# A change to a kernel

A Trainium2 kernel in raw Bass. Each change is traced through the code before it is run; then its result is given, and at the end why.

## The inputs

The reference program's inputs, by name, type and shape:

~~~text
x: float32 [16, 512, 384]
adj: float32 [16, 512, 512]
L0_gnn_Wq: float32 [384, 384]
L0_gnn_bq: float32 [384]
L0_gnn_Wk: float32 [384, 384]
L0_gnn_bk: float32 [384]
L0_gnn_Wv: float32 [384, 384]
L0_gnn_bv: float32 [384]
L0_gnn_beta: float32 []
L1_gnn_Wl: float32 [2, 384, 384]
L1_gnn_bl: float32 [2, 384]
L1_gnn_Ws: float32 [2, 384, 384]
L1_gnn_bs: float32 [2, 384]
L1_gnn_Wr: float32 [2, 384, 384]
L1_gnn_br: float32 [2, 384]
L1_gnn_ln_w: float32 [2, 384]
L1_gnn_ln_b: float32 [2, 384]
~~~

## The kernel

This version passes the check below.

~~~python
from contextlib import ExitStack
from math import sqrt
import concourse.bass as bass
from concourse import mybir
F32 = mybir.dt.float32
F16 = mybir.dt.float16
ALU = mybir.AluOpType
ACT = mybir.ActivationFunctionType
P = 128
B, N, D = 16, 512, 384
H = 12
HD = D // H
T = N // P
C = D // P
G = P // HD
UNITS = H * T
STEPS = UNITS // G
LAYERS = 2
PT_RING = 6
SP_RING = 3
W_SCALE = 16.0
SCORE_SCALE = 1.0 / (sqrt(HD) * W_SCALE * W_SCALE)
MASKED = -9000000000000000.0 / SCORE_SCALE
TEMPER = 1.0 / sqrt(D)
LN_EPS, CTX_EPS = 1e-5, 1e-12
BIG = 3.0e38
PACK = 16 * 3 * G
WQ, WK, WV = 0, 1, 2
BV, GAIN1, BETA1 = 0, 7, 8
SPLITS = ((0, 0), (0, 1), (1, 0))
def w_mix(layer, mat):
    return 3 + 3 * layer + mat
def b_mix(layer, mat):
    return 1 + 3 * layer + mat
PER = {"v": T, "qk": 2 * C, "h1": C, "xt": C, "gt": C, "u": LAYERS * T, "pr": LAYERS * 3 * T, "wt": LAYERS * T,
       "cx": LAYERS * T, "ot": C}
def side_work(attending, mixing, ahead, lagging=True):
    out = []
    if attending:
        out += [(0, "v", 0, 0), (1, "v", 0, 1), (3, "v", 0, 2), (5, "v", 0, 3), (6, "qk", 0, 4)]
        out += [(20, "ot", 0, 0), (36, "ot", 0, 1)]
    if lagging:
        out += [(3.5, "ot", -1, 2)]
    if mixing:
        for layer in range(LAYERS):
            s = 20 * layer
            out += [(7, "xt", -1, d) if layer == 0 else (25, "gt", -1, d) for d in range(C)]
            out += [(s + 8.5 + t, "u", -1, T * layer + t) for t in range(T)]
            out += [(s + 12 + p * 2 // 3, "pr", -1, 3 * T * layer + p) for p in range(3 * T)]
            out += [(s + 15 + t, "wt", -1, T * layer + t) for t in range(T)]
            out += [(s + 20 + t, "cx", -1, T * layer + t) for t in range(T)]
    if attending:
        out += [(8, "qk", 0, 5)]
    if ahead:
        out += [(18 + 3 * d / 4, "h1", 1, d) for d in range(C)]
        out += [(24, "qk", 1, 0), (24.5, "qk", 1, 1), (44, "qk", 1, 2), (46, "qk", 1, 3)]
    return sorted(out, key=lambda w: w[0])
def banks(work):
    table, last = {}, {}
    for r, (slot, kind, db, k) in enumerate(work):
        bank = (len(work) - 1 - r) % 3
        table[kind, db, k] = (bank, last.get(bank))
        last[bank] = (kind, db, k)
    return table, last
def build(nc, x, adj, weights, rows, cols, beta, out):
    ctx = ExitStack()
    with ctx:
        def sb(name, shape, dt=F32):
            return ctx.enter_context(nc.sbuf_tensor(name, shape, dt))
        def sem(name):
            return ctx.enter_context(nc.semaphore(name))
        w16 = sb("w16", [P, 9, C, 2, D], F16)
        q_pack = sb("q_pack", [3 * HD, H, N], F16)
        k_pack = sb("k_pack", [3 * HD, H, N], F16)
        qk_split = sb("qk_split", [P, 2, 2, N], F16)
        v_nat = sb("v_nat", [P, T, D])
        h1t = sb("h1t", [P, 2, C, N], F16)
        ht = sb("ht", [P, 2, C, N], F16)
        x_res = sb("x_res", [P, T, D])
        x2 = sb("x2", [P, T, D])
        xn = sb("xn", [P, T, D])
        maskb = sb("maskb", [P, T, N])
        mask_t = sb("mask_t", [P, N])
        adj_mix = sb("adj_mix", [P, T, N])
        sp = sb("sp", [P, SP_RING, N])
        pt = sb("pt", [P, PT_RING, N])
        u_sb = sb("u_sb", [P, T, N])
        wt = sb("wt", [P, 2, T, N], F16)
        wd = sb("wd", [P, 2, 2, T, P], F16)
        h16 = sb("h16", [P, 2, 2, T, D], F16)
        hf = sb("hf", [P, 2, D])
        hs = sb("hs", [P, T, D])
        hr = sb("hr", [P, 2, N])
        o_t = sb("o_t", [P, N])
        o_n = sb("o_n", [P, T, P])
        row_t = sb("row_t", [P, 9, D])
        col_t = sb("col_t", [P, 4, C])
        col16 = sb("col16", [P, 2, C])
        beta_t = sb("beta_t", [P, 2])
        ident = sb("ident", [P, P])
        tri = sb("tri", [P, 2, 2, P], F16)
        neg_max = sb("neg_max", [P, UNITS])
        z_att = sb("z_att", [P, UNITS])
        rz_att = sb("rz_att", [P, UNITS])
        u_stat = sb("u_stat", [P, 6, T])
        ln_st = sb("ln_st", [P, 4, T, 2, 6])
        ln_mv = sb("ln_mv", [P, 4, T, 2])
        ln_ve = sb("ln_ve", [P, 4, T])
        ln_rs = sb("ln_rs", [P, 4, T])
        minus_half = sb("minus_half", [P, T])
        ps_s = ctx.enter_context(nc.psum_tensor("ps_s", [P, 2, N], F32))
        ps_pt = ctx.enter_context(nc.psum_tensor("ps_pt", [P, 2, N], F32))
        ps_o = ctx.enter_context(nc.psum_tensor("ps_o", [P, N], F32))
        ps_side = ctx.enter_context(nc.psum_tensor("ps_side", [P, 3, N], F32))
        filled = {k: sem(f"filled_{k}") for k in PER}
        emptied = {k: sem(f"emptied_{k}") for k in PER}
        consts = sem("consts")
        w_made = sem("w_made")
        const_dma = sem("const_dma")
        rows_loaded = sem("rows_loaded")
        w_loaded = [sem(f"w_loaded{j}") for j in range(4)]
        w_hi = sem("w_hi")
        w_lo = sem("w_lo")
        scored = sem("scored")
        masked = sem("masked")
        exped = sem("exped")
        p_turned = sem("p_turned")
        pt_ready = sem("pt_ready")
        pv_done = sem("pv_done")
        o_t_ready = sem("o_t_ready")
        rz_ready = sem("rz_ready")
        x_res_ready = sem("x_res_ready")
        mask_loaded = [sem(f"mask_loaded{t}") for t in range(T)]
        mask_half = sem("mask_half")
        mask_ready = sem("mask_ready")
        x1_loaded = sem("x1_loaded")
        xr_loaded = sem("xr_loaded")
        adj_loaded = sem("adj_loaded")
        x2_saved = sem("x2_saved")
        stored = sem("stored")
        h1_hi = sem("h1_hi")
        qk_hi = sem("qk_hi")
        packed = [[sem(f"packed{w}{m}") for m in range(C)] for w in range(2)]
        xt_hi = sem("xt_hi")
        gt_hi = sem("gt_hi")
        gt_lo = sem("gt_lo")
        u_exp = sem("u_exp")
        u_weighted = sem("u_weighted")
        u_den = sem("u_den")
        u_inv = sem("u_inv")
        u_norm = sem("u_norm")
        u_diag = sem("u_diag")
        pr_hi = sem("pr_hi")
        pr_lo = sem("pr_lo")
        wt_hi = sem("wt_hi")
        wd_ready = sem("wd_ready")
        ln_stat = [sem(f"ln_stat{k}") for k in range(4)]
        ln_aggr = [sem(f"ln_aggr{k}") for k in range(4)]
        ln_eps = [sem(f"ln_eps{k}") for k in range(4)]
        ln_inv = [sem(f"ln_inv{k}") for k in range(4)]
        ln_out = [sem(f"ln_out{k}") for k in range(4)]
        fin_gain = sem("fin_gain")
        fin_pre = sem("fin_pre")
        fin = sem("fin")
        LN1, LN2, CTX0, CTX1 = range(4)
        NCONST = 4
        def later(i):
            return not isinstance(i, int) or i > 0
        def count(eng, value):
            return value if isinstance(value, int) else eng.to_reg(value)
        def nodes(t):
            return slice(P * t, P * t + P)
        def by_tile(dram, i):
            if isinstance(i, int):
                return dram[i].rearrange("(t p) d -> p t d", p=P)
            return dram[bass.ds(i, 1)].rearrange("o (t p) d -> p (o t) d", p=P)
        PRE, FIRST, SECOND, BODY, LAST, TAIL = "pre", "first", "second", "body", "last", "tail"
        WORK = {PRE: [(0, "h1", 1, d) for d in range(C)] + [(0, "qk", 1, k) for k in range(4)],
                FIRST: side_work(True, False, True, False), SECOND: side_work(True, True, True),
                BODY: side_work(True, True, True), LAST: side_work(True, True, False),
                TAIL: side_work(False, True, False)}
        BEFORE = {FIRST: PRE, SECOND: FIRST, BODY: SECOND, LAST: BODY, TAIL: LAST}
        TABLE = {k: banks(w)[0] for k, w in WORK.items()}
        ENDS = {k: banks(w)[1] for k, w in WORK.items()}
        MIXING, AHEAD = (SECOND, BODY, LAST, TAIL), (FIRST, SECOND, BODY)
        def unit(i, n):
            if n >= 0:
                return (i, n) if isinstance(i, int) and i < B or not isinstance(i, int) else None
            return (i - 1, n + UNITS) if later(i) else None
        def bank_of(phase, kind, db, k):
            return TABLE[phase][kind, db, k][0]
        def pieces(phase, slot, kinds):
            return [w for w in WORK[phase] if int(w[0]) == slot and w[1] in kinds]
        STATS_SLOTS = (39, 40, 41, 43)
        MIX_WEIGHT_SLOTS = (3, 7, 11, 15, 19, 23)
        def stage_of(j):
            return j if j < 2 else 2 + j % 2
        def turn_of(j):
            return 1 if j < 2 else j // 2
        def staged(j):
            if j < 2:
                flat = pt[:, :, :].rearrange("p r n -> p (r n)")[:, j * C * D:(j + 1) * C * D]
            else:
                flat = (u_sb, adj_mix)[j % 2][:, :, :].rearrange("p t n -> p (t n)")[:, 0:C * D]
            return flat.rearrange("p (c d) -> p c d", c=C)
        block = ctx.enter_context(nc.Block())
        @block.tensor
        def _(pe):
            def take_bank(phase, i, kind, db, k):
                bank, before = TABLE[phase][kind, db, k]
                shift = 0
                if before is None and phase in BEFORE:
                    before, shift = ENDS[BEFORE[phase]].get(bank), -1
                if before is not None:
                    bk, bdb, bidx = before
                    pe.wait_ge(emptied[bk], PER[bk] * (i + bdb + shift) + bidx + 1)
                return ps_side[:, bank, :]
            def split_product(dst, left, right, chunks):
                last = None
                terms = [(c, a, b) for c in chunks for a, b in SPLITS]
                for n, (c, a, b) in enumerate(terms):
                    last = nc.tensor.matmul(dst, left(c, a), right(c, b), start=(n == 0),
                                            stop=(n == len(terms) - 1))
                return last
            def turn(dst, src, tiles):
                for j in tiles:
                    last = nc.tensor.transpose(dst[:, nodes(j)], src(j), ident[:, :])
                return last
            def piece(phase, i, kind, db, k):
                b = i + db
                dst = take_bank(phase, i, kind, db, k)
                layer = k // (PER[kind] // LAYERS) if kind in ("u", "pr", "wt", "cx") else 0
                if kind == "v":
                    pe.wait_ge(emptied["h1"], PER["h1"] * b + C)
                    if isinstance(b, int) and b == 0:
                        pe.wait_ge(w_lo, 3)
                    last = split_product(dst[:, 0:D], lambda c, a: h1t[:, a, c, nodes(k)],
                                         lambda c, a: w16[:, WV, c, a, :], range(C))
                elif kind == "qk":
                    pe.wait_ge(emptied["h1"], PER["h1"] * b + C)
                    last = split_product(dst, lambda c, a: w16[:, WQ + k % 2, c, a, nodes(k // 2)],
                                         lambda c, a: h1t[:, a, c, :], range(C))
                elif kind in ("h1", "xt", "gt"):
                    ln = {"h1": LN1, "xt": LN2, "gt": CTX0}[kind]
                    pe.wait_ge(ln_out[ln], T * b + T)
                    last = turn(dst, lambda j: xn[:, j, nodes(k)], range(T))
                elif kind == "u":
                    if layer == 0:
                        pe.wait_ge(emptied["xt"], PER["xt"] * b + C)
                    else:
                        pe.wait_ge(gt_hi, C * b + C)
                        pe.wait_ge(gt_lo, C * b + C)
                    last = split_product(dst, lambda c, a: ht[:, a, c, nodes(k % T)], lambda c, a: ht[:, a, c, :],
                                         range(C))
                elif kind == "pr":
                    mat, t = (k % (3 * T)) // T, k % T
                    if isinstance(b, int) and b == 0:
                        pe.wait_ge(w_lo, 9)
                    last = split_product(dst[:, 0:D], lambda c, a: ht[:, a, c, nodes(t)],
                                         lambda c, a: w16[:, w_mix(layer, mat), c, a, :], range(C))
                elif kind == "wt":
                    pe.wait_ge(u_norm, PER["u"] * b + k + 1)
                    last = turn(dst, lambda j: u_sb[:, k % T, nodes(j)], range(T))
                elif kind == "cx":
                    t = k % T
                    if t == 0:
                        pe.wait_ge(emptied["wt"], PER["wt"] * b + T * (layer + 1))
                        pe.wait_ge(wd_ready, 2 * (PER["wt"] * b + T * (layer + 1)))
                        pe.wait_ge(pr_hi, 2 * LAYERS * T * b + 2 * T * (layer + 1))
                        pe.wait_ge(pr_lo, 2 * LAYERS * T * b + 2 * T * (layer + 1))
                    terms = [(side, c) for c in range(T) for side in range(2)
                             if c == t or (c > t and side == 0) or (c < t and side == 1)]
                    n = 0
                    for side, c in terms:
                        for a, bb in SPLITS:
                            lhs = wd[:, side, a, t, :] if c == t else wt[:, a, c, nodes(t)]
                            last = nc.tensor.matmul(dst[:, 0:D], lhs, h16[:, side, bb, c, :], start=(n == 0),
                                                    stop=(n == 3 * len(terms) - 1))
                            n += 1
                else:
                    pe.wait_ge(o_t_ready, C * b + k + 1)
                    last = turn(dst, lambda j: o_t[:, nodes(j)], range(T))
                last.then_inc(filled[kind], 1)
            def side(phase, i, slot):
                for _, kind, db, k in pieces(phase, slot, PER):
                    piece(phase, i, kind, db, k)
            def scores(i, n):
                m, t, g = n // 16, n // 4 % 4, n % 4
                if n % 16 == 0:
                    for w in range(2):
                        pe.wait_ge(packed[w][m], PACK * (i + 1))
                if n >= 2 or later(i):
                    pe.wait_ge(masked, UNITS * i + n - 1)
                h = G * m + g
                nc.tensor.matmul(ps_s[:, n % 2, :], q_pack[:, h, nodes(t)], k_pack[:, h, :], start=True,
                                 stop=True).then_inc(scored, 1)
            def turn_probs(i, n):
                pe.wait_ge(exped, UNITS * i + n + 1)
                if n >= 2 or later(i):
                    pe.wait_ge(pt_ready, UNITS * i + n - 1)
                turn(ps_pt[:, n % 2, :], lambda j: sp[:, n % SP_RING, nodes(j)], range(T)).then_inc(p_turned, 1)
            def values(i, k):
                m, t = k // T, k % T
                pe.wait_ge(pt_ready, UNITS * i + G * k + G)
                if k == 0:
                    pe.wait_ge(emptied["v"], PER["v"] * i + T)
                if t == 0 and (m > 0 or later(i)):
                    pe.wait_ge(o_t_ready, C * i + m)
                for c in range(T):
                    for g in range(G):
                        last = nc.tensor.matmul(ps_o[HD * g:HD * g + HD, nodes(t)],
                                                v_nat[:, c, P * m + HD * g:P * m + HD * g + HD],
                                                pt[:, (G * k + g) % PT_RING, nodes(c)], start=(c == 0),
                                                stop=(c == T - 1), tile_position=(0, HD * g))
                last.then_inc(pv_done, 1)
            def iteration(phase, i):
                for n in range(UNITS):
                    if n == 2 and unit(i, n - 6):
                        values(i - 1, STEPS - 1)
                    if unit(i, n) and n + 1 < UNITS:
                        scores(i, n + 1)
                    elif phase in AHEAD:
                        scores(i + 1, 0)
                    side(phase, i, n)
                    if n % G == 2 and n > 2 and unit(i, n - 6):
                        values(i, (n - 6) // G)
                    if unit(i, n - 1):
                        turn_probs(*unit(i, n - 1))
            pe.wait_ge(consts, NCONST)
            pe.wait_ge(w_lo, 2)
            side(PRE, -1, 0)
            scores(0, 0)
            iteration(FIRST, 0)
            iteration(SECOND, 1)
            with pe.Fori(2, B - 1) as i:
                iteration(BODY, i)
            iteration(LAST, B - 1)
            iteration(TAIL, B)
        @block.scalar
        def _(act):
            def exps(i, n):
                act.wait_ge(masked, UNITS * i + n + 1)
                nc.scalar.activation(sp[:, n % SP_RING, :], sp[:, n % SP_RING, :], ACT.Exp,
                                     bias=neg_max[:, n:n + 1], scale=-1.0,
                                     accum_out=z_att[:, n:n + 1]).then_inc(exped, 1)
            def take_probs(i, n):
                act.wait_ge(p_turned, UNITS * i + n + 1)
                if n >= PT_RING or later(i):
                    act.wait_ge(pv_done, STEPS * i + (n - PT_RING) // G + 1)
                nc.scalar.activation(pt[:, n % PT_RING, :], ps_pt[:, n % 2, :], ACT.Copy).then_inc(pt_ready, 1)
            def take_output(i, m):
                act.wait_ge(pv_done, STEPS * i + T * (m + 1))
                if m > 0 or later(i):
                    act.wait_ge(filled["ot"], C * i + m)
                nc.scalar.activation(o_t[:, :], ps_o[:, :], ACT.Copy).then_inc(o_t_ready, 1)
            def side(phase, i, slot):
                for _, kind, db, k in pieces(phase, slot, ("h1", "qk", "xt", "gt", "u", "pr", "wt")):
                    b = i + db
                    src = ps_side[:, bank_of(phase, kind, db, k), :]
                    if kind == "pr" and k % (3 * T) >= 2 * T:
                        continue
                    if kind not in ("u", "pr"):
                        act.wait_ge(filled[kind], PER[kind] * b + k + 1)
                    if kind == "h1":
                        nc.scalar.activation(h1t[:, 0, k, :], src, ACT.Relu).then_inc(h1_hi, 1)
                    elif kind == "xt":
                        nc.scalar.activation(ht[:, 0, k, :], src, ACT.Relu).then_inc(xt_hi, 1)
                    elif kind == "qk":
                        w, m = k % 2, k // 2
                        if m > 0:
                            act.wait_ge(packed[w][m - 1], PACK * (b + 1))
                        elif later(b):
                            act.wait_ge(packed[w][C - 1], PACK * b)
                        nc.scalar.activation(qk_split[:, w, 0, :], src, ACT.Identity,
                                             bias=col16[:, w, m:m + 1]).then_inc(qk_hi, 1)
                    elif kind == "gt":
                        if k > 1 or later(b):
                            act.wait_ge(gt_lo, C * b + max(k - 1, 0))
                            act.wait_ge(gt_hi, C * b + max(k - 1, 0))
                        nc.scalar.activation(hr[:, k % 2, :], src, ACT.Relu, bias=col_t[:, 3, k:k + 1],
                                             scale=col_t[:, 2, k:k + 1]).then_inc(emptied["gt"], 1)
                    elif kind == "u":
                        t = k % T
                        act.wait_ge(emptied["u"], PER["u"] * b + k + 1)
                        nc.scalar.activation(u_sb[:, t, :], u_sb[:, t, :], ACT.Exp, bias=u_stat[:, 0, t:t + 1],
                                             scale=-1.0, accum_out=u_stat[:, 1, t:t + 1]).then_inc(u_exp, 1)
                    elif kind == "pr":
                        mat, t = (k % (3 * T)) // T, k % T
                        act.wait_ge(emptied["pr"], PER["pr"] * b + k + 1)
                        nc.scalar.activation(h16[:, mat, 0, t, :], hf[:, k % 2, :], ACT.Copy).then_inc(pr_hi, 1)
                    else:
                        t = k % T
                        nc.scalar.activation(wt[:, 0, :, nodes(t)], src.rearrange("p (c q) -> p c q", c=T),
                                             ACT.Copy).then_inc(wt_hi, 1)
            def weight_hi(j):
                act.wait_ge(w_loaded[stage_of(j)], 16 * turn_of(j))
                nc.scalar.activation(w16[:, j, :, 0, :], staged(j), ACT.Copy, scale=W_SCALE).then_inc(w_hi, 1)
            def iteration(phase, i):
                for n in range(UNITS):
                    if unit(i, n):
                        exps(i, n)
                    if unit(i, n - 2):
                        take_probs(*unit(i, n - 2))
                    if n == 2 and unit(i, n - 6):
                        take_output(i - 1, C - 1)
                    if n in (19, 35) and unit(i, n):
                        take_output(i, n // 16 - 1)
                    if phase == FIRST and n in MIX_WEIGHT_SLOTS:
                        weight_hi(3 + MIX_WEIGHT_SLOTS.index(n))
                    side(phase, i, n)
            act.wait_ge(consts, NCONST)
            for j in range(3):
                weight_hi(j)
            act.wait_ge(w_lo, 2)
            side(PRE, -1, 0)
            iteration(FIRST, 0)
            iteration(SECOND, 1)
            with act.Fori(2, B - 1) as i:
                iteration(BODY, i)
            iteration(LAST, B - 1)
            iteration(TAIL, B)
        @block.vector
        def _(dve):
            def mask_scores(i, n):
                t = n // 4 % 4
                if n < G * T and n % G == 0:
                    dve.wait_ge(mask_ready, T * i + t + 1)
                if n >= SP_RING or later(i):
                    dve.wait_ge(p_turned, UNITS * i + n - SP_RING + 1)
                due = count(dve, UNITS * i + n + 1)
                dve.wait_ge(consts, NCONST)
                dve.wait_ge(scored, due)
                nc.vector.tensor_tensor_reduce(sp[:, n % SP_RING, :], ps_s[:, n % 2, :], maskb[:, t, :],
                                               -SCORE_SCALE, BIG, ALU.add, ALU.min,
                                               neg_max[:, n:n + 1]).then_inc(masked, 1)
            def make_mask(b, t):
                dve.wait_ge(mask_loaded[t], 16 * (b + 1))
                if t > 0 or later(b):
                    dve.wait_ge(mask_ready, T * b + t)
                nc.vector.tensor_scalar(mask_t[:, :], maskb[:, t, :], 0.0, MASKED, ALU.is_le,
                                        ALU.mult).then_inc(mask_half, 1)
                dve.wait_ge(mask_half, T * b + t + 1)
                nc.vector.scalar_tensor_tensor(out=maskb[:, t, :], in0=maskb[:, t, :], scalar=beta_t[:, 1:2],
                                               in1=mask_t[:, :], op0=ALU.mult, op1=ALU.add).then_inc(mask_ready, 1)
            def normalise_output(i, m):
                n0 = 16 * m
                dve.wait_ge(exped, UNITS * i + n0 + 16)
                nc.vector.reciprocal(rz_att[:, n0:n0 + 16], z_att[:, n0:n0 + 16]).then_inc(rz_ready, 1)
            def stats(ln, src, t, part=0):
                nc.vector.bn_stats(ln_st[:, ln, t, part, :], src).then_inc(ln_stat[ln], 1)
            def aggregate(ln, b):
                parts = 2 if ln == LN2 else 1
                due = count(dve, parts * (T * b + T))
                dve.wait_ge(consts, NCONST)
                dve.wait_ge(ln_stat[ln], due)
                for t in range(T):
                    nc.vector.bn_aggr(ln_mv[:, ln, t, :],
                                      ln_st[:, ln, t, 0:parts, :].rearrange("p a s -> p (a s)")).then_inc(ln_aggr[ln], 1)
            def normalise(ln, b, src):
                dve.wait_ge(ln_inv[ln], b + 1)
                for t in range(T):
                    nc.vector.tensor_scalar(xn[:, t, :], src[:, t, :], ln_mv[:, ln, t, 0:1], ln_rs[:, ln, t:t + 1],
                                            ALU.subtract, ALU.mult).then_inc(ln_out[ln], 1)
            def side(phase, i, slot):
                for _, kind, db, k in pieces(phase, slot, PER):
                    b = i + db
                    src = ps_side[:, bank_of(phase, kind, db, k), :]
                    layer = k // (PER[kind] // LAYERS) if kind in ("u", "pr", "wt", "cx") else 0
                    if kind == "v":
                        if isinstance(b, int) and b == 0 and k == 0:
                            dve.wait_ge(rows_loaded, 16)
                        if later(b) and k == 0:
                            dve.wait_ge(pv_done, STEPS * b)
                        dve.wait_ge(filled["v"], PER["v"] * b + k + 1)
                        nc.vector.scalar_tensor_tensor(out=v_nat[:, k, :], in0=src[:, 0:D], scalar=1.0 / W_SCALE,
                                                       in1=row_t[:, BV, :], op0=ALU.mult,
                                                       op1=ALU.add).then_inc(emptied["v"], 1)
                    elif kind == "qk":
                        w, m = k % 2, k // 2
                        dve.wait_ge(qk_hi, PER["qk"] * b + k + 1)
                        nc.vector.scalar_tensor_tensor(out=qk_split[:, w, 1, :], in0=src, scalar=col16[:, w, m:m + 1],
                                                       in1=qk_split[:, w, 0, :], op0=ALU.add,
                                                       op1=ALU.subtract).then_inc(emptied["qk"], 1)
                    elif kind in ("h1", "xt"):
                        dst, hi = (h1t, h1_hi) if kind == "h1" else (ht, xt_hi)
                        dve.wait_ge(hi, C * b + k + 1)
                        nc.vector.scalar_tensor_tensor(out=dst[:, 1, k, :], in0=src, scalar=0.0, in1=dst[:, 0, k, :],
                                                       op0=ALU.max, op1=ALU.subtract).then_inc(emptied[kind], 1)
                    elif kind == "gt":
                        dve.wait_ge(emptied["gt"], C * b + k + 1)
                        nc.vector.tensor_copy(ht[:, 0, k, :], hr[:, k % 2, :]).then_inc(gt_hi, 1)
                        if k % 2 == 0:
                            dve.wait_ge(gt_hi, C * b + k + 1)
                            nc.vector.tensor_tensor(ht[:, 1, k, :], hr[:, k % 2, :], ht[:, 0, k, :],
                                                    ALU.subtract).then_inc(gt_lo, 1)
                    elif kind == "u":
                        t = k % T
                        dve.wait_ge(filled["u"], PER["u"] * b + k + 1)
                        nc.vector.tensor_scalar(u_sb[:, t, :], src, -TEMPER, BIG, ALU.mult, ALU.min,
                                                accum_out=u_stat[:, 0, t:t + 1]).then_inc(emptied["u"], 1)
                    elif kind == "pr":
                        mat, t = (k % (3 * T)) // T, k % T
                        if mat < 2:
                            q0 = 2 * T * layer
                            if q0 + mat * T + t >= 2 or later(b):
                                dve.wait_ge(pr_lo, 2 * T * LAYERS * b + q0 + mat * T + t - 1)
                        dve.wait_ge(filled["pr"], PER["pr"] * b + k + 1)
                        dst = hf[:, k % 2, :] if mat < 2 else hs[:, t, :]
                        nc.vector.scalar_tensor_tensor(out=dst, in0=src[:, 0:D], scalar=1.0 / W_SCALE,
                                                       in1=row_t[:, b_mix(layer, mat), :], op0=ALU.mult,
                                                       op1=ALU.add).then_inc(emptied["pr"], 1)
                    elif kind == "wt":
                        t = k % T
                        dve.wait_ge(wt_hi, PER["wt"] * b + k + 1)
                        nc.vector.tensor_tensor(wt[:, 1, :, nodes(t)], src.rearrange("p (c q) -> p c q", c=T),
                                                wt[:, 0, :, nodes(t)], ALU.subtract).then_inc(emptied["wt"], 1)
                    elif kind == "cx":
                        t = k % T
                        if t == 0:
                            dve.wait_ge(u_diag, PER["u"] * b + T * (layer + 1))
                            dve.wait_ge(emptied["pr"], PER["pr"] * b + 3 * T * (layer + 1))
                        dve.wait_ge(filled["cx"], PER["cx"] * b + k + 1)
                        nc.vector.scalar_tensor_tensor(out=xn[:, t, :], in0=hs[:, t, :], scalar=u_stat[:, 5, t:t + 1],
                                                       in1=src[:, 0:D], op0=ALU.mult,
                                                       op1=ALU.add).then_inc(emptied["cx"], 1)
                        dve.wait_ge(emptied["cx"], PER["cx"] * b + k + 1)
                        stats(CTX0 + layer, xn[:, t, :], t)
                    else:
                        dve.wait_ge(rz_ready, C * b + k + 1)
                        if k > 0 or later(b):
                            dve.wait_ge(x_res_ready, C * b + k)
                        dve.wait_ge(filled["ot"], PER["ot"] * b + k + 1)
                        nc.vector.tensor_tensor(o_n[:, :, :].rearrange("p t (g e) -> p (t g) e", g=G),
                                                src.rearrange("p (a e) -> p a e", e=HD),
                                                rz_att[:, 16 * k:16 * k + 16].unsqueeze(2).to_broadcast([P, 16, HD]),
                                                ALU.mult).then_inc(emptied["ot"], 1)
            def between(phase, i, slot):
                mixing, ahead, b = phase in MIXING, phase in AHEAD, i - 1
                if mixing:
                    if slot == 5:
                        dve.wait_ge(x_res_ready, C * b + C)
                        for t in range(T):
                            stats(LN2, x_res[:, t, D - P:D], t, 1)
                    if slot == 5.5:
                        aggregate(LN2, b)
                    if slot == 6:
                        if later(b):
                            dve.wait_ge(fin, T * b)
                        normalise(LN2, b, x_res)
                    for layer in range(LAYERS):
                        s = slot - 20 * layer
                        k0 = PER["u"] * b + T * layer
                        if s in range(9, 9 + T):
                            t = s - 9
                            if layer == 0 and t == 0:
                                dve.wait_ge(adj_loaded, 16 * (b + 1))
                            dve.wait_ge(u_exp, k0 + t + 1)
                            nc.vector.tensor_tensor_reduce(u_sb[:, t, :], u_sb[:, t, :], adj_mix[:, t, :], 1.0, 0.0,
                                                           ALU.mult, ALU.add,
                                                           u_stat[:, 2, t:t + 1]).then_inc(u_weighted, 1)
                        if s == 13:
                            dve.wait_ge(u_weighted, k0 + T)
                            nc.vector.scalar_tensor_tensor(out=u_stat[:, 3, :], in0=u_stat[:, 1, :], scalar=1e-10,
                                                           in1=u_stat[:, 2, :], op0=ALU.mult,
                                                           op1=ALU.add).then_inc(u_den, 1)
                            dve.wait_ge(u_den, LAYERS * b + layer + 1)
                            nc.vector.reciprocal(u_stat[:, 4, :], u_stat[:, 3, :]).then_inc(u_inv, 1)
                        if s == 16:
                            for t in range(T):
                                dve.wait_ge(u_norm, k0 + t + 1)
                                nc.vector.tensor_tensor_reduce(mask_t[:, nodes(t)], u_sb[:, t, nodes(t)], ident[:, :], 1.0, 0.0,
                                                               ALU.mult, ALU.add,
                                                               u_stat[:, 5, t:t + 1]).then_inc(u_diag, 1)
                    if slot == 23.5:
                        aggregate(CTX0, b)
                    if slot == 24:
                        normalise(CTX0, b, xn)
                    if slot == 43.5:
                        aggregate(CTX1, b)
                    if slot == 44:
                        normalise(CTX1, b, xn)
                    if slot in (45, 46, 47, 47.5):
                        t = (45, 46, 47, 47.5).index(slot)
                        if t == 0:
                            dve.wait_ge(x2_saved, 16 * (b + 1))
                        dve.wait_ge(fin_pre, T * b + t + 1)
                        nc.vector.scalar_tensor_tensor(out=x2[:, t, :], in0=xn[:, t, :], scalar=0.0,
                                                       in1=x2[:, t, :], op0=ALU.max,
                                                       op1=ALU.add).then_inc(fin, 1)
                if phase != TAIL and slot in STATS_SLOTS:
                    if slot == STATS_SLOTS[0]:
                        dve.wait_ge(x_res_ready, C * i + C - 1)
                    t = STATS_SLOTS.index(slot)
                    stats(LN2, x_res[:, t, 0:D - P], t)
                if phase != TAIL and slot == 8:
                    make_mask(i, T - 1)
                if slot % 16 == 2 and unit(i, slot - 6):
                    before, first = unit(i, slot - 6)
                    normalise_output(before, first // 16)
                if ahead:
                    if slot in range(11, 11 + T):
                        if slot == 11:
                            dve.wait_ge(x1_loaded, 16 * (i + 2))
                        stats(LN1, xn[:, slot - 11, :], slot - 11)
                    if slot == 14.5:
                        aggregate(LN1, i + 1)
                    if slot == 16.5:
                        normalise(LN1, i + 1, xn)
                    if slot in (38, 42, 46):
                        make_mask(i + 1, (slot - 38) // 4)
            def weight_lo(j):
                dve.wait_ge(w_hi, j + 1)
                nc.vector.scalar_tensor_tensor(out=w16[:, j, :, 1, :], in0=staged(j), scalar=W_SCALE,
                                               in1=w16[:, j, :, 0, :], op0=ALU.mult,
                                               op1=ALU.subtract).then_inc(w_lo, 1)
            def iteration(phase, i):
                for n in range(UNITS):
                    if unit(i, n) and n + 1 < UNITS:
                        mask_scores(i, n + 1)
                    elif phase in AHEAD:
                        mask_scores(i + 1, 0)
                    if phase == FIRST and n in MIX_WEIGHT_SLOTS:
                        weight_lo(3 + MIX_WEIGHT_SLOTS.index(n))
                    between(phase, i, n)
                    side(phase, i, n)
                    between(phase, i, n + 0.5)
            dve.wait_ge(const_dma, 32)
            nc.vector.tensor_scalar(col16[:, :, :], col_t[:, 0:2, :], W_SCALE, None, ALU.mult).then_inc(consts, 1)
            nc.vector.tensor_scalar(beta_t[:, 1:2], beta_t[:, 0:1], 1.0 / SCORE_SCALE, None,
                                    ALU.mult).then_inc(consts, 1)
            dve.wait_ge(x1_loaded, 16)
            for t in range(T):
                stats(LN1, xn[:, t, :], t)
            aggregate(LN1, 0)
            normalise(LN1, 0, xn)
            for j in range(3):
                weight_lo(j)
            side(PRE, -1, 0)
            for t in range(T - 1):
                make_mask(0, t)
            mask_scores(0, 0)
            iteration(FIRST, 0)
            iteration(SECOND, 1)
            with dve.Fori(2, B - 1) as i:
                iteration(BODY, i)
            iteration(LAST, B - 1)
            iteration(TAIL, B)
        @block.gpsimd
        def _(pool):
            def inverse_root(ln, b):
                due = count(pool, T * b + T)
                pool.wait_ge(consts, NCONST)
                pool.wait_ge(ln_aggr[ln], due)
                nc.gpsimd.tensor_scalar(ln_ve[:, ln, :], ln_mv[:, ln, :, 1], LN_EPS if ln in (LN1, LN2) else CTX_EPS,
                                        1.0, ALU.add, ALU.mult).then_inc(ln_eps[ln], 1)
                pool.wait_ge(ln_eps[ln], b + 1)
                nc.gpsimd.tensor_tensor(ln_rs[:, ln, :], ln_ve[:, ln, :], minus_half[:, :],
                                        ALU.pow).then_inc(ln_inv[ln], 1)
            def side(phase, i, slot):
                for _, kind, db, k in pieces(phase, slot, ("gt", "pr", "wt", "ot")):
                    b = i + db
                    if kind == "gt":
                        if k % 2 == 0:
                            continue
                        pool.wait_ge(gt_hi, C * b + k + 1)
                        nc.gpsimd.tensor_tensor(ht[:, 1, k, :], hr[:, k % 2, :], ht[:, 0, k, :],
                                                ALU.subtract).then_inc(gt_lo, 1)
                    elif kind == "pr":
                        layer, mat, t = k // (3 * T), (k % (3 * T)) // T, k % T
                        if mat == 2:
                            continue
                        pool.wait_ge(pr_hi, 2 * T * LAYERS * b + 2 * T * layer + T * mat + t + 1)
                        nc.gpsimd.tensor_tensor(h16[:, mat, 1, t, :], hf[:, k % 2, :], h16[:, mat, 0, t, :],
                                                ALU.subtract).then_inc(pr_lo, 1)
                    elif kind == "wt":
                        t = k % T
                        pool.wait_ge(emptied["wt"], PER["wt"] * b + k + 1)
                        for above in range(2):
                            nc.gpsimd.tensor_tensor(wd[:, above, :, t, :], wt[:, :, t, nodes(t)], tri[:, above, :, :],
                                                    ALU.mult).then_inc(wd_ready, 1)
                    else:
                        if k == 0:
                            pool.wait_ge(xr_loaded, 16 * (b + 1))
                        pool.wait_ge(emptied["ot"], C * b + k + 1)
                        nc.gpsimd.tensor_tensor(x_res[:, :, nodes(k)], x_res[:, :, nodes(k)], o_n[:, :, :],
                                                ALU.add).then_inc(x_res_ready, 1)
            def between(phase, i, slot):
                mixing, ahead, b = phase in MIXING, phase in AHEAD, i - 1
                if mixing:
                    for at, ln in ((5, LN2), (23, CTX0), (43, CTX1)):
                        if slot == at:
                            inverse_root(ln, b)
                    for layer in range(LAYERS):
                        if slot == 13 + 20 * layer:
                            due = count(pool, LAYERS * b + layer + 1)
                            pool.wait_ge(consts, NCONST)
                            pool.wait_ge(u_inv, due)
                            for t in range(T):
                                nc.gpsimd.tensor_scalar(u_sb[:, t, :], u_sb[:, t, :], u_stat[:, 4, t:t + 1], 1.0,
                                                        ALU.mult, ALU.mult).then_inc(u_norm, 1)
                    if slot == 44:
                        for t in range(T):
                            pool.wait_ge(ln_out[CTX1], T * b + t + 1)
                            nc.gpsimd.tensor_tensor(xn[:, t, :], xn[:, t, :], row_t[:, GAIN1, :],
                                                    ALU.mult).then_inc(fin_gain, 1)
                            pool.wait_ge(fin_gain, T * b + t + 1)
                            nc.gpsimd.tensor_tensor(xn[:, t, :], xn[:, t, :], row_t[:, BETA1, :],
                                                    ALU.add).then_inc(fin_pre, 1)
                if ahead:
                    if slot == 15:
                        inverse_root(LN1, i + 1)
            def iteration(phase, i):
                for n in range(UNITS):
                    side(phase, i, n)
                    between(phase, i, n)
            nc.gpsimd.memset(ident[:, :], 0.0).then_inc(w_made, 1)
            nc.gpsimd.memset(tri[:, :, :, :], 1.0).then_inc(w_made, 1)
            nc.gpsimd.memset(minus_half[:, :], -0.5).then_inc(w_made, 1)
            pool.wait_ge(w_made, 3)
            nc.gpsimd.affine_select(out=ident[:, :], in_=ident[:, :], compare_op=ALU.not_equal, fill=1.0, base=0,
                                    pattern=[[-1, P]], channel_multiplier=1).then_inc(w_made, 1)
            nc.gpsimd.affine_select(out=tri[:, 0, :, :], in_=tri[:, 0, :, :], compare_op=ALU.is_gt, fill=0.0, base=0,
                                    pattern=[[0, 2], [-1, P]], channel_multiplier=1).then_inc(consts, 1)
            nc.gpsimd.affine_select(out=tri[:, 1, :, :], in_=tri[:, 1, :, :], compare_op=ALU.is_gt, fill=0.0, base=0,
                                    pattern=[[0, 2], [1, P]], channel_multiplier=-1).then_inc(consts, 1)
            pool.wait_ge(w_made, 4)
            inverse_root(LN1, 0)
            iteration(FIRST, 0)
            iteration(SECOND, 1)
            with pool.Fori(2, B - 1) as i:
                iteration(BODY, i)
            iteration(LAST, B - 1)
            iteration(TAIL, B)
        @block.sync
        def _(sp_q):
            def pack(b, k):
                w, m = k % 2, k // 2
                due = count(sp_q, PER["qk"] * b + k + 1)
                sp_q.wait_ge(consts, NCONST)
                sp_q.wait_ge(emptied["qk"], due)
                if later(b):
                    due = count(sp_q, UNITS * (b - 1) + 16 * (m + 1))
                    sp_q.wait_ge(consts, NCONST)
                    sp_q.wait_ge(scored, due)
                dst = q_pack if w == 0 else k_pack
                order = (0, 0, 1) if w == 0 else (0, 1, 0)
                for r, half in enumerate(order):
                    for g in range(G):
                        sp_q.dma_start(dst[HD * r:HD * r + HD, G * m + g, :],
                                       qk_split[HD * g:HD * g + HD, w, half, :]).then_inc(packed[w][m], 16)
            def load_mask(b, t):
                src = by_tile(adj, b)[:, t, :]
                if later(b):
                    due = count(sp_q, UNITS * (b - 1) + 16 * (C - 1) + G * (t + 1))
                    sp_q.wait_ge(consts, NCONST)
                    sp_q.wait_ge(masked, due)
                sp_q.dma_start(maskb[:, t, :], src).then_inc(mask_loaded[t], 16)
            def iteration(phase, i):
                mixing, ahead, b = phase in MIXING, phase in AHEAD, i - 1
                for slot in range(UNITS):
                    if phase != TAIL:
                        if slot == 0:
                            load_mask(i, T - 1)
                    if mixing and slot == 6:
                        if later(b):
                            due = count(sp_q, 16 * b)
                            sp_q.wait_ge(consts, NCONST)
                            sp_q.wait_ge(stored, due)
                        due = count(sp_q, C * b + C)
                        sp_q.wait_ge(consts, NCONST)
                        sp_q.wait_ge(x_res_ready, due)
                        sp_q.dma_start(x2[:, :, :], x_res[:, :, :]).then_inc(x2_saved, 16)
                    if phase != TAIL and slot == 6:
                        src = by_tile(x, i)
                        if mixing:
                            due = count(sp_q, 16 * (b + 1))
                            sp_q.wait_ge(consts, NCONST)
                            sp_q.wait_ge(x2_saved, due)
                            due = count(sp_q, T * b + T)
                            sp_q.wait_ge(consts, NCONST)
                            sp_q.wait_ge(ln_out[LN2], due)
                        sp_q.dma_start(x_res[:, :, :], src).then_inc(xr_loaded, 16)
                    if ahead and slot == 7:
                        src = by_tile(x, i + 1)
                        if mixing:
                            due = count(sp_q, C * b + C)
                            sp_q.wait_ge(consts, NCONST)
                            sp_q.wait_ge(filled["xt"], due)
                        else:
                            due = count(sp_q, C * (i + 1))
                            sp_q.wait_ge(consts, NCONST)
                            sp_q.wait_ge(filled["h1"], due)
                        sp_q.dma_start(xn[:, :, :], src).then_inc(x1_loaded, 16)
                    if phase != TAIL and slot == 34:
                        src = by_tile(adj, i)
                        if mixing:
                            due = count(sp_q, PER["u"] * b + PER["u"])
                            sp_q.wait_ge(consts, NCONST)
                            sp_q.wait_ge(u_weighted, due)
                        else:
                            sp_q.wait_ge(w_lo, 8)
                        sp_q.dma_start(adj_mix[:, :, :], src).then_inc(adj_loaded, 16)
                    if ahead and slot in (35, 39, 43):
                        load_mask(i + 1, (slot - 35) // 4)
                    if phase == FIRST and slot in MIX_WEIGHT_SLOTS:
                        load_weight(3 + MIX_WEIGHT_SLOTS.index(slot))
                    if phase != TAIL and slot == 9:
                        for k in (4, 5):
                            pack(i, k)
                    for _, kind, db, k in pieces(phase, slot, ("qk",)):
                        if db == 1:
                            pack(i + 1, k)
                    if mixing and slot == UNITS - 1:
                        dst = by_tile(out, b)
                        due = count(sp_q, T * b + T)
                        sp_q.wait_ge(consts, NCONST)
                        sp_q.wait_ge(fin, due)
                        sp_q.dma_start(dst, x2[:, :, :]).then_inc(stored, 16)
            def load_weight(j):
                if j >= 4:
                    sp_q.wait_ge(w_lo, j - 1)
                sp_q.dma_start(staged(j), weights[j].rearrange("(c p) n -> p c n", p=P)).then_inc(
                    w_loaded[stage_of(j)], 16)
            sp_q.dma_start(xn[:, :, :], by_tile(x, 0)).then_inc(x1_loaded, 16)
            sp_q.dma_start(col_t[:, :, :], cols).then_inc(const_dma, 16)
            sp_q.dma_start(beta_t[:, 0:1], beta).then_inc(const_dma, 16)
            for j in range(3):
                load_weight(j)
            for t in range(T - 1):
                load_mask(0, t)
            sp_q.dma_start(row_t[:, :, :], rows).then_inc(rows_loaded, 16)
            for k in range(4):
                pack(0, k)
            iteration(FIRST, 0)
            iteration(SECOND, 1)
            with sp_q.Fori(2, B - 1) as i:
                iteration(BODY, i)
            iteration(LAST, B - 1)
            iteration(TAIL, B)
            sp_q.wait_ge(stored, 16 * B)
def kernel(**inputs):
    import numpy as _np
    import concourse.bacc as _bacc
    from concourse import mybir as _mybir
    from concourse.bass_utils import run_bass_kernel_spmd as _run
    a = {k: _np.asarray(v) for k, v in inputs.items()}
    mats = [a["L0_gnn_Wq"], a["L0_gnn_Wk"], a["L0_gnn_Wv"]]
    vecs = [a["L0_gnn_bv"]]
    for layer in range(LAYERS):
        mats += [a["L1_gnn_" + n][layer].T for n in ("Wl", "Wr", "Ws")]
        vecs += [a["L1_gnn_" + n][layer] for n in ("bl", "br", "bs")]
    vecs += [a["L1_gnn_ln_w"][1], a["L1_gnn_ln_b"][1]]
    columns = [v.reshape(C, P).T for v in (a["L0_gnn_bq"], a["L0_gnn_bk"], a["L1_gnn_ln_w"][0], a["L1_gnn_ln_b"][0])]
    arrays = {
        "x": _np.ascontiguousarray(a["x"]),
        "adj": _np.ascontiguousarray(a["adj"]),
        "weights": _np.ascontiguousarray(_np.stack(mats)),
        "rows": _np.ascontiguousarray(_np.broadcast_to(_np.stack(vecs)[None], (P, 9, D))),
        "cols": _np.ascontiguousarray(_np.stack(columns, axis=1)),
        "beta": _np.ascontiguousarray(_np.broadcast_to(a["L0_gnn_beta"].reshape(1, 1), (P, 1))),
    }
    nc = _bacc.Bacc("TRN2", target_bir_lowering=False, num_devices=1)
    args = {k: nc.dram_tensor(f"in_{k}", v.shape, _mybir.dt.from_np(v.dtype), kind="ExternalInput").ap()
            for k, v in arrays.items()}
    out = nc.dram_tensor("out_0", (B, N, D), _mybir.dt.float32, kind="ExternalOutput").ap()
    build(nc, args["x"], args["adj"], args["weights"], args["rows"], args["cols"], args["beta"], out)
    r = _run(nc, [{f"in_{k}": v for k, v in arrays.items()}], core_ids=[0])
    return r.results[0]["out_0"]
~~~

## The check

Each version is built for the chip and then run in the instruction-level simulator with its race detector on. The run must end, and the outputs must be finite and agree with the reference within bounds. A version can fail by a data race, a semaphore race, a deadlock, NaN or inf, wrong values, a read of memory that it has not written, or a refusal by the build. The simulator fills memory that was never written with NaN and refuses most reads of bytes that still belong to an earlier tile. The race detector takes semaphore waits and drains, with what follows from them, as order. Queue order serves between TensorE's matmuls and transposes, except in the row-tile case below; on another engine it does not order a compute instruction's write after an earlier compute instruction's read, whatever the distance. It also counts as data races, when nothing orders them, two engines on one PSUM bank and 32-partition quadrant, reads included; two matmuls from different row tiles of one tiling mode into one bank and quadrant; and two Pool instructions in which different Q7 cores both read or both write the same 16 partitions, the cores being counted from each operand's start partition. A wait on an engine's compute instruction covers its earlier compute instructions. Most reads of SBUF or PSUM bytes last written under another tensor's name are refused, padding included.

## Change 1, to the kernel above

~~~diff
--- before.py
+++ after.py
@@ -725,6 +725,12 @@
                                     pattern=[[0, 2], [1, P]], channel_multiplier=-1).then_inc(consts, 1)
             pool.wait_ge(w_made, 4)
             inverse_root(LN1, 0)
+            for m in range(2):
+                pool.wait_ge(emptied["qk"], 2 * m + 2)
+                for r, half in enumerate((0, 1, 0)):
+                    for g in range(G):
+                        nc.gpsimd.dma_start(k_pack[HD * r:HD * r + HD, G * m + g, :],
+                                            qk_split[HD * g:HD * g + HD, 1, half, :]).then_inc(packed[1][m], 16)
             iteration(FIRST, 0)
             iteration(SECOND, 1)
             with pool.Fori(2, B - 1) as i:
@@ -802,8 +808,8 @@
                         sp_q.dma_start(adj_mix[:, :, :], src).then_inc(adj_loaded, 16)
                     if ahead and slot in (35, 39, 43):
                         load_mask(i + 1, (slot - 35) // 4)
-                    if phase == FIRST and slot in MIX_WEIGHT_SLOTS:
-                        load_weight(3 + MIX_WEIGHT_SLOTS.index(slot))
+                    if phase == FIRST and slot in MIX_WEIGHT_SLOTS[:-2]:
+                        load_weight(5 + MIX_WEIGHT_SLOTS.index(slot))
                     if phase != TAIL and slot == 9:
                         for k in (4, 5):
                             pack(i, k)
@@ -817,19 +823,23 @@
                         sp_q.wait_ge(fin, due)
                         sp_q.dma_start(dst, x2[:, :, :]).then_inc(stored, 16)
             def load_weight(j):
-                if j >= 4:
+                if j >= 5:
                     sp_q.wait_ge(w_lo, j - 1)
                 sp_q.dma_start(staged(j), weights[j].rearrange("(c p) n -> p c n", p=P)).then_inc(
                     w_loaded[stage_of(j)], 16)
             sp_q.dma_start(xn[:, :, :], by_tile(x, 0)).then_inc(x1_loaded, 16)
             sp_q.dma_start(col_t[:, :, :], cols).then_inc(const_dma, 16)
             sp_q.dma_start(beta_t[:, 0:1], beta).then_inc(const_dma, 16)
-            for j in range(3):
-                load_weight(j)
-            for t in range(T - 1):
-                load_mask(0, t)
+            load_weight(0)
+            load_weight(1)
+            load_mask(0, 0)
+            load_weight(2)
+            load_mask(0, 1)
+            load_mask(0, 2)
+            load_weight(4)
             sp_q.dma_start(row_t[:, :, :], rows).then_inc(rows_loaded, 16)
-            for k in range(4):
+            load_weight(3)
+            for k in (0, 2):
                 pack(0, k)
             iteration(FIRST, 0)
             iteration(SECOND, 1)
~~~

### Trace

1. The diff, hunk by hunk.
 - Pool: after `inverse_root(LN1, 0)`, two trips wait on `emptied["qk"]` and issue 9 × (G = 128/32 = 4)... PACK = 16·3·G, so 3·G = 12 DMAs each, from `qk_split[:, 1, half]` to `k_pack`, with `packed[1][m]` += 16.
 - Sync, in `iteration`: `MIX_WEIGHT_SLOTS[:-2]` = (3, 7, 11, 15) now load j = 5, 6, 7, 8.
 - `load_weight`: the guard `j >= 4` becomes `j >= 5`; it governs `staged(j)` and `w_loaded[stage_of(j)]`.
 - Sync, at the start: masks are interleaved with weights, weights 4 and 3 are loaded early, and `pack(0, k)` keeps only k = 0 and 2.

2. Pool packing, constants. HD = 384/12 = 32, G = 4, 3·HD = 96 rows. Each trip gives 12 increments of 16 = 192 = PACK. The old `pack(0, 1)` and `pack(0, 3)` used w = 1 with m = 0 and 1 and order (0, 1, 0) for K; the new loop writes the same rows, heads and halves. `scores` waits `packed[w][m] >= PACK * (i + 1)`, which is 192 for batch 0. Source and destination are both F16, so no cast arises, and Pool may issue plain DMAs.

3. Does the Pool wait cover the bytes it reads? For m = 0 it waits `emptied["qk"]` >= 2. DVE increments it in order k = 0, 1, so 2 means that the K half (w = 1) has its low part; that DVE instruction had waited `qk_hi`, so the high part is ordered as well. For m = 1 it waits 4, that is k = 3. Could k = 3 overwrite `qk_split[:, 1]` while the m = 0 DMAs read? ACT waits `packed[1][0] >= PACK` before writing k = 3, and DVE follows ACT through `qk_hi`. That wait closes it.

4. Could the increments of `packed[1][0]` from Pool and from Sync meet the same wait? Batch 1's `pack(1, 1)` waits for `emptied["qk"]` of batch 1, which follows ACT's k = 1 write, which follows ACT's batch-0 k = 3 wait on `packed[1][0] >= 192`. For `packed[1][1]`, ACT's batch-0 k = 5 waits it at 192. Every Pool increment is therefore in before Sync adds more. The two sources do not compete.

5. Deadlock question. Pool stops at `emptied["qk"]` 2, then 4. DVE's qk k = 0..3 in PRE need ACT, which needs `packed[0][0]` for k = 2 (Sync's `pack(0, 0)`) and `packed[1][0]` for k = 3 (Pool's m = 0). Sync's `pack(0, 0)` waits only `emptied["qk"] >= 1`. Before that Sync issues weights and masks, and none of those calls now waits. The LN1 work precedes the Pool loop, so the PE transposes are fed. No cycle is present.

6. Weight staging. `stage_of(j)` is j for 0 and 1, otherwise 2 + j % 2. `staged(j)` gives `pt` for 0 and 1, and `(u_sb, adj_mix)[j % 2]` beyond that. So:
 - j = 2 → `u_sb`, `w_loaded[2]`, turn 1.
 - j = 3 → `adj_mix`, `w_loaded[3]`, turn 1.
 - j = 4 → `u_sb`, `w_loaded[2]`, turn 2.
 - j = 5 → `adj_mix`, `w_loaded[3]`, turn 2.
 Weights 2 and 4 share one buffer and one semaphore.

7. Early `load_weight(3)`: does it meet any earlier use of `adj_mix`? No earlier weight sits there, and the adjacency load comes at slot 34 behind `w_lo >= 8`. It has a free buffer.

8. Early `load_weight(4)`: is its write into `u_sb` ordered after weight 2's use? Before the change, `if j >= 4: sp_q.wait_ge(w_lo, j - 1)` made it wait `w_lo >= 3`, which is the end of DVE's `weight_lo(2)`. With `j >= 5` there is no wait for j = 4. Sync issues load 2, mask 1, mask 2, load 4 with nothing between them that waits. Both DMAs write `u_sb` flat columns 0 to C·D = 1152 of fp32 on all 128 partitions. The Trainium skill's DMA page states that two DMAs through the same engine or queue are not ordered in their writes, and that a completion semaphore is the only order. So the two writes are unordered.

9. The readers of weight 2: ACT's `weight_hi(2)` waits `w_loaded[2] >= 16`, and DVE's `weight_lo(2)` waits `w_hi >= 3`. Both read `u_sb`. Nothing puts load 4 after either of them, because Sync never waits on `w_lo` here. DMA 4's write therefore also conflicts with both reads on every schedule.

10. The same semaphore is touched too: `w_loaded[2]` receives 16 from load 2 and 16 from load 4 with neither ordered before ACT's wait for 16. The skill warns that two DMAs in flight on one semaphore can fill the count between them, so a semaphore race is a second consequence. DMA 4's increments come only after its data writes, so the conflicting memory write is met before the mixed increments. Values could be wrong as well, with weight 4's data used as Wv, but that follows from the race.

11. Later loads: load 5 at slot 3 waits `w_lo >= 4`, supplied by DVE's slot 3 `weight_lo(3)`; load 6 at slot 7 waits 5; load 7 at slot 11 waits 6; load 8 at slot 15 waits 7. Each covers the previous occupant (3, 4, 5, 6), and each is supplied by DVE in the same slot. DVE's LN1 statistics at slot 11 need `x1_loaded`, issued at Sync's slot 7 after load 5 only, so no cycle forms.

12. Masks interleaved: `load_mask(0, 0..2)` have their own semaphores and `maskb` rows, and their order against weights is immaterial.

13. Weighing. The Pool packing, the early load 3 and the later weight slots hold. Weight 4's DMA into `u_sb`, without the `w_lo >= 3` wait, conflicts with weight 2's DMA and its two readers whatever the timing. The forecast is a data race on `u_sb`, with a semaphore race on `w_loaded[2]` as the close alternative.

Verdict before the run: it fails with a data race (chance of passing: 3 in 100).

### Result

The version failed with a data race.

~~~text
RaceCondition: Single-core race (core 0)
WRITE(u_sb) without proper synchronization with prior op WRITE(u_sb) that updates w_loaded2 to 16, but this WRITE only waited on w_loaded2 >= 0. Both are SDMA packets (numbered per (queue, engine) ring, over the whole run, in the order their producers registered them): prior is packets on HWDGE queue of SP (qSPDynamicHW) engines 0,1,2,3,4,5,6,7,8,9,10,11,12,13,14,15 (#6 on engine 0); current is packets on HWDGE queue of SP (qSPDynamicHW) engines 0,1,2,3,4,5,6,7,8,9,10,11,12,13,14,15 (#9 on engine 0): same ring (engine 0), but no packet from #6 up to (not including) #9 carries DMB or WB, and a  [cut]
Prior Instruction I-10188 :  SP DMACopy out=[dt.float32@u_sb_set:[[2048, 128], [384, 3], [1, 384]]] in=[dt.float32@in_weights_set+294912:[[384, 128], [49152, 3], [1, 384]]] queue=qSPDynamicHW mode=Copy oob_is_err=True cce_op=AluOpType.bypass single_packet=False ant_dge_precooked=True  update:S[w_loaded2]+=16
Current Instruction I-10191 :  SP DMACopy out=[dt.float32@u_sb_set:[[2048, 128], [384, 3], [1, 384]]] in=[dt.float32@in_weights_set+589824:[[384, 128], [49152, 3], [1, 384]]] queue=qSPDynamicHW mode=Copy oob_is_err=True cce_op=AluOpType.bypass single_packet=False ant_dge_precooked=True  update:S[w_loaded2]+=16
~~~

## Trying a fix

Step 8 found this fault: prior I-10188 is weight 2's load, current I-10191 weight 4's, both writing u_sb; "w_loaded2 >= 0" is the missing wait. The message is cut. Restoring `j >= 4` supplies `w_lo >= 3`, covering both readers and the semaphore of steps 9 and 10.

~~~diff
--- before.py
+++ after.py
@@ -824,5 +824,5 @@
                         sp_q.dma_start(dst, x2[:, :, :]).then_inc(stored, 16)
             def load_weight(j):
-                if j >= 5:
+                if j >= 4:
                     sp_q.wait_ge(w_lo, j - 1)
                 sp_q.dma_start(staged(j), weights[j].rearrange("(c p) n -> p c n", p=P)).then_inc(
~~~

Load 4 now waits for `weight_lo(2)`, which follows `weight_hi(2)` and load 2, so the write and its increments are ordered. The new risk is a deadlock, since Sync stops before `rows`, load 3 and its packs. DVE reaches `w_lo` 3 before `side(PRE, -1, 0)` and needs only loads already issued, so no cycle forms. Load 3 still needs no wait. A hidden fault in Pool's packing remains possible, but its counts hold. Chance of passing: 93 in 100.

The patched version stopped with an error in the simulator.

~~~text
RuntimeError: Attempt to update semaphore #155 packed10 but it's being used by a software dma
~~~

### A second try, on top of the first

The race on u_sb is gone, and another fault that it hid now shows. The message names packed10, that is `packed[1][0]`, and says that a software DMA is using it, but names no instruction. Change 1 gave that semaphore increments from Pool's DMAs, which are software DMAs; Sync's `pack(1, 1)` at slot 24 of FIRST also adds to it, through the hardware path, and is likely the refused update. Step 4 ordered the two sources, but order does not lift this refusal. `packed[1][1]` has the same slip through `pack(1, 3)`. A repair has to give Pool's 24 DMAs semaphores of their own. Batch 0's waits in `scores` and in ACT's qk branch then read those at PACK, and later batches wait for one PACK less on `packed[1][0]` and `packed[1][1]`. Pool's packing stays.

~~~diff
--- before.py
+++ after.py
@@ -142,4 +142,5 @@
         qk_hi = sem("qk_hi")
         packed = [[sem(f"packed{w}{m}") for m in range(C)] for w in range(2)]
+        pool_packed = [sem(f"pool_packed{m}") for m in range(2)]
         xt_hi = sem("xt_hi")
         gt_hi = sem("gt_hi")
@@ -169,4 +170,11 @@
         def count(eng, value):
             return value if isinstance(value, int) else eng.to_reg(value)
+        def await_pack(eng, w, m, b):
+            if w == 0 or m == 2:
+                eng.wait_ge(packed[w][m], PACK * (b + 1))
+            elif later(b):
+                eng.wait_ge(packed[w][m], PACK * b)
+            else:
+                eng.wait_ge(pool_packed[m], PACK)
         def nodes(t):
             return slice(P * t, P * t + P)
@@ -289,5 +297,5 @@
                 if n % 16 == 0:
                     for w in range(2):
-                        pe.wait_ge(packed[w][m], PACK * (i + 1))
+                        await_pack(pe, w, m, i)
                 if n >= 2 or later(i):
                     pe.wait_ge(masked, UNITS * i + n - 1)
@@ -369,5 +377,5 @@
                         w, m = k % 2, k // 2
                         if m > 0:
-                            act.wait_ge(packed[w][m - 1], PACK * (b + 1))
+                            await_pack(act, w, m - 1, b)
                         elif later(b):
                             act.wait_ge(packed[w][C - 1], PACK * b)
@@ -731,5 +739,5 @@
                     for g in range(G):
                         nc.gpsimd.dma_start(k_pack[HD * r:HD * r + HD, G * m + g, :],
-                                            qk_split[HD * g:HD * g + HD, 1, half, :]).then_inc(packed[1][m], 16)
+                                            qk_split[HD * g:HD * g + HD, 1, half, :]).then_inc(pool_packed[m], 16)
             iteration(FIRST, 0)
             iteration(SECOND, 1)
~~~

Each semaphore now has one kind of DMA behind it. Pool's 12 DMAs a trip give 192, which is PACK; Sync's first batch on `packed[1][0]` and `packed[1][1]` is batch 1, so batch b has given PACK * b. The waits stand at the same places, so `k_pack` and `qk_split` keep their order. The risk is a miscounted wait or a later hidden fault, such as a limit on Pool's queue; two more semaphores fit. Chance of passing: 87 in 100.

The patched version passed the check.

The run confirms both edits together: the guard orders weight 4, and Pool's increments have their own semaphores (not run on a chip). No run tested the new semaphores without the guard. The runs do not prove which update was refused. The second try's "A repair has to give" is too strict: issuing the later batches' packs on these two semaphores from Pool as well would also leave each with one kind of DMA (not run). The race is cured; the split ends the mix that the simulator refused. Weight 4's load gives up its overlap with `weight_lo(2)`, and `rows`, load 3 and Sync's first packs queue behind that wait.

## Why change 1 failed

The deciding rule, in the Trainium skill's DMA page, is that one ring does not order two writes. Before the change the guard `j >= 4` protected `u_sb`: weight 4 waited for `w_lo >= 3`, so for `weight_lo(2)` and, through it, for `weight_hi(2)` and its wait on `w_loaded[2]`.

A chip could be harmed (not run): weight 4 can replace weight 2 in `u_sb` before ACT or DVE reads it, and mixed increments can satisfy the wait for 16 early.

The second fault has another rule. The simulator refuses an update from another kind of DMA to a semaphore that a software DMA is using, even where waits order the two sources. Before the change all increments of `packed[1][0]` and `packed[1][1]` came from Sync's DMAs. The change moved batch 0's to Pool and left the later batches' on Sync. What a chip does with such a shared semaphore no run shows.

The trace in hindsight. The forecast of a data race was right, by the real cause, and step 8 decided it. The result settles that step's write pair; the reads of step 9 and the shared `w_loaded[2]` of step 10 were not reported.

The trace missed the second fault. Step 4 rightly orders Pool's increments before Sync's, but its "The two sources do not compete" does not make the sharing allowed, and step 13's "The Pool packing" among the parts that hold was refuted by the first try's run.

Step 1 has a false count, "issue 9 × (G = 128/32 = 4)"; the loop issues 3·4 = 12 DMAs per trip, as the same line then says. Step 5 says that `pack(0, 0)` "waits only" on `emptied["qk"]`; it also waits on `consts`, which adds no cycle. The patched version keeps Pool's packing and the early loads.

To carry over. When loads into a shared staging buffer move earlier or a guard's threshold changes, list which indices share a buffer and check that each later load still waits for the last reader of the earlier one. When a DMA moves to another issuing engine, check also which kind of DMA else adds to its semaphore: order between the two is not enough.
